# A change to a kernel

A Trainium2 kernel in raw Bass. Each change is traced through the code before it is run; then its result is given, and at the end why.

## The inputs

From the reference program:

~~~python
kernel_name = 'mk_prb_d1_jaxref_r8_3a9162'
~~~

The reference program's inputs, by name, type and shape:

~~~text
L0_attn_x: float32 [8, 512, 128]
L0_attn_norm_w: float32 [128]
L0_attn_in_proj_w: float32 [512, 128]
L0_attn_conv_w: float32 [256, 1, 4]
L0_attn_conv_b: float32 [256]
L0_attn_x_proj_w: float32 [40, 256]
L0_attn_dt_proj_w: float32 [256, 8]
L0_attn_dt_proj_b: float32 [256]
L0_attn_A_log: float32 [256, 16]
L0_attn_D_param: float32 [256]
L0_attn_out_proj_w: float32 [128, 256]
L0_ffn_w_router: float32 [8, 128]
L0_ffn_w_gate: float32 [8, 128, 352]
L0_ffn_w_up: float32 [8, 128, 352]
L0_ffn_w_down: float32 [8, 352, 128]
~~~

## The kernel

This version passes the check below. Parts that the changes do not touch are left out, as marked.

~~~python
import numpy as np
import concourse.bass as bass
from concourse import mybir
from contextlib import ExitStack
FP32 = mybir.dt.float32
BF16 = mybir.dt.bfloat16
ALU = mybir.AluOpType
ACT = mybir.ActivationFunctionType
AX = mybir.AxisListType
def build(nc, x, norm_w, w_in, conv_w, conv_b, x_proj, x_proj_r, dt_proj, dt_b, a_log, d_par, w_out,
          w_router, w_gate, w_up, w_down, ident, rank8, before, steps, pick, x_slots, y_slots, out):
    P = 128
    NB, T, H = 8, 512, 128
    TT = T // P
    NT = NB * TT
    NH = 2
    C = NH * P
    S = 16
    K = conv_w.shape[0]
    R = dt_proj.shape[0]
    E, F = w_gate.shape[0], w_gate.shape[2]
    FC = [(f, min(128, F - f)) for f in range(0, F, 128)]
    NJ = 72
    assert NJ * P >= 2 * NT * P + E * (P - 1) and x_slots.shape[0] == NJ * P
    MB = NJ // (NB - 2)
    KB = 96
    ND = 4
    NG = 4
    LN_EPS = 1e-5
    RMS_EPS = float(np.finfo(np.float32).eps)
    ST_LN, ST_RMS, ST_NORM, ST_TOP, ST_SEL, ST_SLOT, ST_TILE = 7, 15, 20, 33, 34, 55, 59
    ctx = ExitStack()
    with ctx:
        def sb(name, shape, dt=FP32):
            return ctx.enter_context(nc.sbuf_tensor(name, shape, dt))
        def sem(name):
            return ctx.enter_context(nc.semaphore(name))
        id_sb = sb("id_sb", [P, P])
# ... lines 39 to 52 left out
        wg_sb = sb("wg_sb", [P, E, F])
        wu_sb = sb("wu_sb", [P, E, F])
        wd_sb = sb("wd_sb", [P, E, 3, H])
# ... lines 56 to 78 left out
        texp = sb("texp", [1, NJ], mybir.dt.int32)
        acc = x_sb
        xs = [sb(f"xs{i}", [P, H]) for i in range(2)]
        xT = sb("xT", [P, P])
        th = sb("th", [P, F])
        ga = sb("ga", [P, F])
        hid = sb("hid", [P, F])
        hidT = sb("hidT", [P, len(FC), P])
        ys = [sb(f"ys{i}", [P, H]) for i in range(2)]
# ... lines 88 to 91 left out
        b_row = [sb(f"b_row{i}", [KB, T], BF16) for i in range(2)]
        b_rem = sb("b_rem", [KB, T])
        b_mid = sb("b_mid", [KB, T], BF16)
        b_all = sb("b_all", [P, 2, T])
        pick_sb = sb("pick_sb", [KB, S])
        pick_bf = sb("pick_bf", [KB, S, P], BF16)
# ... lines 98 to 120 left out
        bank = [ctx.enter_context(nc.psum_tensor(f"bank{i}", [P, 512], FP32)) for i in range(8)]
        DBU = bank[0:2]
        HT = [bank[2 + q][:, :].rearrange("p (a c) -> p a c", a=2) for q in range(2)]
        YB = bank[2:4]
        FB = bank[4:6]
        GB, UB = bank[6], bank[7]
        TB = (bank[0:2], bank[6:8])
        names = """in_small in_taps in_x0 in_x1 in_x2 in_x3 in_moe fill w_scaled ones xn_c rk_mm scat xs_in0 xs_in1 xt_mm xt_rdy th_rdy ga_rdy hid_rdy hq_mm hq_rdy dn_mm ys_rdy ys_out0 ys_out1 gat0 gat1 gat2 gat3 comb dbuT_a sp_corr a_ready stats_bn st rms_rt xn_w xh_w xn_pe xnT_a xnT_c xh_pe xhT_c
                   lgmm lg_c rt exp_rt rt_p x_pad acc_w g_mm u_mm
                   bb_mm bb_cp dbu_p pick_rdy pick_dve br_mm br_hi br_rem br_mid br_rdy dbu_rdy da_rdy h_rdy ht_rdy y_acc
# ... lines 131 to 133 left out
        BEGIN = {"o_mm": 1, "hid_rdy": 1, "hq_rdy": 1, "dn_mm": 1, "u_mm": 1, "ga_rdy": 1, "hq_mm": 1, "ys_rdy": 1,
                 "ys_out0": 16, "ys_out1": 16, "xh_pe": 2, "xn_pe": 2, "xnT_a": 2, "xhT_c": 2, "lgmm": 2 * TT, "bb_cp": 2, "dbu_p": 4}
        def begin(eng, *mine):
            for name in mine:
                eng.sem_inc(s[name], BEGIN[name])
        def wait(eng, name, val):
            val = val + BEGIN.get(name, 0)
            if isinstance(val, int) and val <= 0:
                return
            eng.wait_ge(s[name], val)
        MOE = [k for k in range(S) if k % 4 != 3]
        assert len(MOE) == MB and MB % 2 == 0
        def tile_of(b, k):
            return (b - 1) * MB + sum(m < k for m in MOE)
        def par_of(k):
            return sum(m < k for m in MOE) % 2
        def half_of(b, k):
            return (b - 1) * (MB // 2) + sum(m < k for m in MOE) // 2
        MSTEPS = (NB - 2) * S
        Z_STEP = {8: 1, 9: 0}
# ... lines 154 to 156 left out
        SMALL = 16 * 16
        NX, XT = 4, NT // 4
        zblk = g_sb[:, 0, 0:P]
        @block.sync
        def _(sp):
# ... lines 162 to 165 left out
            sp.wait_ge(s["in_small"], SMALL)
            sp.wait_ge(s[f"in_x{NX - 1}"], 16)
            sp.dma_start(x_slots.rearrange("(p a) h -> p (a h)", p=P).rearrange("p (r c) -> p r c", c=P),
                         zblk[:, :].unsqueeze(1).to_broadcast([P, NJ, P])).then_inc(s["fill"], 16)
            sp.dma_start(wg_sb[:, :, :], w_gate.rearrange("e h f -> h e f")).then_inc(s["in_moe"], 16)
            sp.dma_start(wu_sb[:, :, :], w_up.rearrange("e h f -> h e f")).then_inc(s["in_moe"], 16)
            for c, (f0, fn) in enumerate(FC):
                sp.dma_start(wd_sb[0:fn, :, c, :], w_down[:, f0:f0 + fn, :].rearrange("e f h -> f e h")).then_inc(s["in_moe"], 16)
            def load(j, q):
                wait(sp, "xt_mm", j - 1)
                sp.dma_start(xs[q][:, :], x_slots[bass.ds(j * P, P), :]).then_inc(s[f"xs_in{q}"], 16)
            def store(j, q):
                wait(sp, "ys_rdy", j + 1)
                sp.dma_start(y_slots[bass.ds(j * P, P), :], ys[q][:, :]).then_inc(s[f"ys_out{q}"], 16)
            sp.wait_ge(s["scat"], 16 * 2 * NT)
            load(0, 0)
            load(1, 1)
            store(0, 0)
            with sp.Fori(1, NJ // 2) as i:
                load(2 * i, 0)
                store(2 * i - 1, 1)
                load(2 * i + 1, 1)
                store(2 * i, 0)
            store(NJ - 1, 1)
            for b in range(NB):
                if b < NB - 1:
                    sp.wait_ge(s["comb"], 2 * TT * (b + 1))
                else:
                    sp.wait_ge(s["o_rdy"], NB)
                sp.dma_start(out_v[:, b * TT:(b + 1) * TT, :], acc[:, b * TT:(b + 1) * TT, :]).then_inc(s["o_out"], 16)
            sp.wait_ge(s["o_out"], 16 * NB)
        def remainder(eng, ops, b):
            eng.wait_ge(s["sp_corr"], b + 1)
            ops.tensor_tensor(sp_m[:, :, :], sp_m[:, :, :], sp_y[:, :, :], ALU.subtract).then_inc(s["sp_rem"], 1)
        def softplus(eng, ops, b, q):
            eng.wait_ge(s["sp_rem"], b + 1)
            eng.wait_ge(s["sp_ln"], b + 1)
            wait(eng, "da_rdy", 2 * S * (b - 1))
            ops.tensor_tensor(delta[q][:, :, :], sp_l[:, :, :], sp_m[:, :, :], ALU.add).then_inc(s["delta_rdy"], 1)
        def input_scale(eng, ops, b, q):
            eng.wait_ge(s["delta_rdy"], b + 1)
            if not isinstance(b, int):
                eng.wait_ge(s["dut_mm"], 2)
            ops.tensor_tensor(du[q][:, :, :], delta[q][:, :, :], u_sb[q][:, :, :], ALU.mult).then_inc(s["du_rdy"], 1)
        @block.scalar
        def _(act):
# ... lines 212 to 224 left out
            def turned(b, q):
                bn, bh = TB[q]
                wait(act, "xn_pe", b + 1)
                wait(act, "lgmm", TT * (b - 1))
                nc.scalar.activation(xnT_st[q], bn[:, :], ACT.Copy).then_inc(s["xnT_a"], 1)
                wait(act, "xh_pe", b + 1)
                nc.scalar.activation(xhT[:, bass.ds(b, 1), K - 1:], bh[:, :], ACT.Copy).then_inc(s["xhT_c"], 1)
            turned(0, 0)
            turned(1, 1)
            act.wait_ge(s["wdt_mm"], 1)
            nc.scalar.activation(wdt_sb[:, :, :].rearrange("p a c -> p (a c)"), bank[3][:, :], ACT.Copy).then_inc(s["wdt_rdy"], 1)
            with act.Fori(1, NB // 2) as j:
                turned(2 * j, 0)
# ... lines 238 to 240 left out
            def decay(b, q, k, halves=(0, 1)):
                n = b * S + k
                for hf in halves:
                    wait(act, "h_rdy", 2 * (n - ND) + hf + 1)
                    if k == 0 and hf == 0:
                        act.wait_ge(s["delta_rdy"], b + 1)
                    nc.scalar.activation(da[k % ND][:, hf, :], delta[q][:, hf, :], ACT.Exp,
                                         scale=a_sb[:, hf, k:k + 1]).then_inc(s["da_rdy"], 1)
            def scaled(b, k):
                q = b % 2
                if b == 0:
                    wait(act, "dbu_rdy", 2 * (k - 1))
                    if k == 0:
                        act.wait_ge(s["dut_rdy"], 2)
                elif k < 4:
                    act.wait_ge(s["h_rdy"], 2 * (b * S + k - 1))
                    act.wait_ge(s["dut_rdy"], 4)
                else:
                    act.wait_ge(s["dbu_rdy"], 2 * (S + k - 3))
                for t in range(TT):
                    last = nc.scalar.activation(dbuT[k % 2][:, t, :], duT[:, t, :], ACT.Copy,
                                                scale=bc_sb[q][:, t, k:k + 1])
                last.then_inc(s["dbuT_a"], 1)
            def input_turned(i):
                for c in range(2):
                    act.wait_ge(s["dut_mm"], 2 * i + c + 1)
                    nc.scalar.activation(duT[:, 2 * c:2 * c + 2, :], FB[1 - c][:, :].rearrange("p (a c) -> p a c", a=2),
                                         ACT.Copy).then_inc(s["dut_rdy"], 1)
            def b_copy(b, k):
                m = (b - 1) * S + k
                act.wait_ge(s["bb_mm"], m + 1)
                wait(act, "dbu_p", 2 * (m - 1))
                nc.scalar.activation(b_all[:, k % 2, :], DBU[k % 2][:, :], ACT.Copy).then_inc(s["bb_cp"], 1)
            def step(b, q, k, more, moe, edge):
                ahead = (b, q, k + 2) if k + 2 < S else (b + 1, 1 - q, k + 2 - S) if more else None
                after_front = k in (4, 6, 7, 8)
                if moe and after_front:
                    experts_in(b, k)
                if not edge:
                    b_copy(ahead[0], ahead[2])
                if ahead:
                    decay(*ahead)
                if moe and not after_front:
                    experts_in(b, k)
                if edge and k == 0 and not more:
                    wait(act, "dbu_p", 2 * (MSTEPS + 2))
                    input_turned(1)
                if edge and k + 1 < S and (more or k > 0):
                    scaled(b, k + 1)
                if k in Z_STEP:
                    z_gate(b, k)
                if moe:
                    experts_out(b, k)
                if more:
                    front(b + 1, 1 - q, k)
            def z_gate(b, k):
                i, hf = k - 8, Z_STEP[k]
                if i == 0:
                    wait(act, "g_rdy", 2 * b)
                act.wait_ge(s["z_mm"], 2 * b + i + 1)
                nc.scalar.activation(zs_sb[:, hf, :], FB[hf][:, :], ACT.Tanh, scale=0.5).then_inc(s["z_th"], 1)
            def experts_in(b, k):
                j, here, prev = tile_of(b, k), k in MOE, k - 1 in MOE
                if prev:
                    wait(act, "hq_mm", j)
                    wait(act, "dn_mm", j - 1)
                    nc.scalar.activation(hidT[:, :, :].rearrange("p c t -> p (c t)"), GB[:, 0:len(FC) * P],
                                         ACT.Copy).then_inc(s["hq_rdy"], 1)
                if here:
                    act.wait_ge(s["xt_mm"], j + 1)
                    wait(act, "u_mm", j)
                    nc.scalar.activation(xT[:, :], UB[:, 0:P], ACT.Copy).then_inc(s["xt_rdy"], 1)
            def experts_out(b, k):
                j, here, prev = tile_of(b, k), k in MOE, k - 1 in MOE
                if prev:
                    q = 1 - par_of(k) if here else par_of(k - 1)
                    wait(act, "dn_mm", j)
                    wait(act, f"ys_out{q}", 16 * half_of(b, k - 1))
                    nc.scalar.activation(ys[q][:, :], UB[:, 0:H], ACT.Copy).then_inc(s["ys_rdy"], 1)
                if here:
                    act.wait_ge(s["g_mm"], j + 1)
                    wait(act, "ga_rdy", j)
                    nc.scalar.activation(th[:, :], GB[:, 0:F], ACT.Tanh, scale=0.5).then_inc(s["th_rdy"], 1)
            def front(b, q, k):
                if k == 3:
                    wait(act, "g_sum", 2 * (b - 1))
                    wait(act, "du_rdy", b - 1)
                    for hf in range(NH):
                        act.wait_ge(s["xc_mm"], 2 * b + hf + 1)
                        nc.scalar.activation(u_sb[q][:, hf, :], FB[hf][:, :], ACT.Silu,
                                             bias=cb_sb[:, hf:hf + 1]).then_inc(s["u_rdy"], 1)
                if k in (5, 6):
                    hf = k - 5
                    if hf == 0:
                        wait(act, "delta_rdy", b)
                    act.wait_ge(s["v_mm"], 2 * b + hf + 1)
                    nc.scalar.activation(sp_m[:, hf, :], FB[hf][:, :], ACT.Relu, bias=dtb_sb[:, hf:hf + 1])
                    nc.scalar.activation(sp_y[:, hf, :], FB[hf][:, :], ACT.Abs,
                                         bias=dtb_sb[:, hf:hf + 1]).then_inc(s["v_out"], 1)
                    act.wait_ge(s["v_out"], 2 * b + hf + 1)
                    nc.scalar.activation(sp_y[:, hf, :], sp_y[:, hf, :], ACT.Exp, scale=-1.0).then_inc(s["sp_exp"], 1)
                if k == 7:
                    act.wait_ge(s["bc_mm"], b + 1)
                    nc.scalar.activation(bc_sb[q][:, :, :], FB[0][:, 0:TT * 2 * S].rearrange("p (t c) -> p t c", t=TT),
                                         ACT.Copy).then_inc(s["bc_rdy"], 1)
                    act.wait_ge(s["sp_w"], b + 1)
                    nc.scalar.activation(sp_l[:, :, :], sp_d[:, :, :], ACT.Ln).then_inc(s["sp_ln"], 1)
                if k == 11:
                    act.wait_ge(s["br_mm"], b)
                    nc.scalar.activation(b_row[q][:, :], FB[0][0:KB, :], ACT.Copy).then_inc(s["br_hi"], 1)
                if k == 13:
                    act.wait_ge(s["br_rem"], b)
                    nc.scalar.activation(b_row[q][32:64, :], b_rem[32:64, :], ACT.Copy)
                    nc.scalar.activation(b_mid[64:96, :], b_rem[64:96, :], ACT.Copy).then_inc(s["br_mid"], 1)
            for k in range(9):
                front(0, 0, k)
# ... lines 357 to 359 left out
            scaled(0, 0)
            for k in range(S):
                step(0, 0, k, True, False, True)
            b_copy(1, 0)
            b_copy(1, 1)
            with act.Fori(0, (NB - 2) // 2) as j:
                for k in range(S):
# ... lines 367 to 372 left out
        def _(pool):
            begin(pool, "dbu_p")
            with nc.allow_non_contiguous_dma(reason="taps over all partitions"):
                pool.dma_start(cw_sb[:, :, :].rearrange("p k c -> p (k c)"),
                               conv_w.rearrange("(a k) c -> a (k c)", a=1).to_broadcast([P, K * C])).then_inc(s["in_taps"], 16)
            nc.gpsimd.memset(xhT[:, :, 0:K - 1], 0.0).then_inc(s["x_pad"], 1)
            nc.gpsimd.memset(xb_sb[:, :, :], 0.0).then_inc(s["pick_rdy"], 1)
            nc.gpsimd.memset(ones_sb[:, :], 1.0).then_inc(s["ones"], 1)
            nc.gpsimd.memset(zero_sb[:, :], 0.0).then_inc(s["ones"], 1)
            nc.gpsimd.memset(zblk, 0.0).then_inc(s["ones"], 1)
            pool.wait_ge(s["in_small"], SMALL)
            pool.wait_ge(s["in_taps"], 16)
# ... lines 385 to 395 left out
            with pool.Fori(0, NB) as b:
                pool.wait_ge(s["xn_w"], b * TT + TT)
                nc.gpsimd.tensor_tensor(acc[:, bass.ds(b * TT, TT), :], x_sb[:, bass.ds(b * TT, TT), :],
                                        xn_all[:, bass.ds(b * TT, TT), :], ALU.add).then_inc(s["acc_w"], 1)
            def scaled(b, q, k):
                m, n = (b - 1) * S + k, b * S + k
                if k == 0:
                    pool.wait_ge(s["du_rdy"], b + 1)
                wait(pool, "bb_cp", m + 1)
                pool.wait_ge(s["h_rdy"], 2 * (n - 1))
                for hf in range(NH):
                    nc.gpsimd.tensor_tensor(dbu[k % 2][:, hf, :], du[q][:, hf, :], b_all[:, k % 2, :],
                                            ALU.mult).then_inc(s["dbu_p"], 1)
            def step(b, q, k, more, back, edge):
                if not edge:
                    if k + 1 < S:
                        scaled(b, q, k + 1)
                    else:
                        scaled(b + 1, 1 - q, 0)
                elif not more and k == 0:
                    scaled(b, q, 1)
                if back and k == 2:
                    gate(b - 1, 1 - q)
                if more:
                    front(b + 1, 1 - q, k)
            def gate(b, q):
                for hf in range(NH):
                    pool.wait_ge(s["g_sum"], 2 * b + hf + 1)
                    if hf == 0:
                        pool.wait_ge(s["z_rdy"], 2 * b + 2)
                    nc.gpsimd.tensor_tensor(g_sb[:, hf, :], g_sb[:, hf, :], zs_sb[:, hf, :], ALU.mult).then_inc(s["g_rdy"], 1)
            def front(b, q, k):
                if k == 9:
                    remainder(pool, nc.gpsimd, b)
                if k == 10:
                    softplus(pool, nc.gpsimd, b, q)
                if k == 11:
                    input_scale(pool, nc.gpsimd, b, q)
            def scatter(n0, n1):
                for n in range(n0, n1):
                    for c in range(2):
                        nc.gpsimd.indirect_dma_start(x_slots, bass.IndirectOffsetOnAxis(ap=slot[:, c, n:n + 1], axis=0),
                                                     xn_all[:, n, :], None).then_inc(s["scat"], 16)
            def gather(n):
                wait(pool, "comb", 2 * (n - NG + 1))
                for c in range(2):
                    nc.gpsimd.indirect_dma_start(yg[:, n % NG, c, :], None, y_slots,
                                                 bass.IndirectOffsetOnAxis(ap=slot[:, c, n:n + 1], axis=0)).then_inc(s[f"gat{n % NG}"], 16)
            pool.wait_ge(s["st"], ST_SLOT)
            pool.wait_ge(s["fill"], 16)
            scatter(0, NT)
            pool.wait_ge(s["dbu_rdy"], 2 * S)
            scaled(1, 1, 0)
            with pool.Fori(0, (NB - 2) // 2) as j:
                for k in range(S):
                    step(2 * j + 1, 1, k, True, True, False)
                for k in range(S):
                    step(2 * j + 2, 0, k, True, True, False)
            wait(pool, "ys_out0", 16 * NJ // 2)
            wait(pool, "ys_out1", 16 * NJ // 2)
            pool.wait_ge(s["sp_rem"], NB)
            for k in range(S):
# ... lines 458 to 462 left out
        def _(dve):
            begin(dve, "hid_rdy", "ga_rdy")
            cnt = [0]
            def st(ins):
                cnt[0] += 1
                ins.then_inc(s["st"], 1)
                dve.wait_ge(s["st"], cnt[0])
# ... lines 470 to 476 left out
            def inverse_root(dst, roots):
                dve.wait_ge(s["rms_rt"], roots)
                st(nc.vector.reciprocal(dst[:, :], root[:, :]))
                st(nc.vector.tensor_tensor(a[:, :], dst[:, :], dst[:, :], ALU.mult))
                st(nc.vector.tensor_tensor(a[:, :], a[:, :], v1[:, :], ALU.mult))
                st(nc.vector.tensor_scalar(a[:, :], a[:, :], -0.5, 1.5, ALU.mult, ALU.add))
                st(nc.vector.tensor_tensor(dst[:, :], dst[:, :], a[:, :], ALU.mult))
# ... lines 484 to 497 left out
            def norm(b, q):
                for t in range(TT):
                    i = b * TT + t
                    nc.vector.tensor_scalar(xn_all[:, bass.ds(i, 1), :], x_sb[:, bass.ds(i, 1), :], mean[:, bass.ds(i, 1)],
                                            rstd[:, bass.ds(i, 1)], ALU.subtract, ALU.mult).then_inc(s["xn_w"], 1)
                wait(dve, "xh_pe", b - 1)
                for t in range(TT):
                    i = b * TT + t
                    dve.wait_ge(s["xn_w"], i + 1)
                    nc.vector.tensor_scalar(xh_st[q][:, t, :], xn_all[:, bass.ds(i, 1), :], rms[:, bass.ds(i, 1)], None,
                                            ALU.mult).then_inc(s["xh_w"], 1)
# ... lines 509 to 511 left out
            dve.wait_ge(s["in_small"], SMALL)
            nc.vector.tensor_copy(pick_bf[:, :, :], pick_sb[:, :].unsqueeze(2).to_broadcast([KB, S, P])).then_inc(s["pick_dve"], 1)
            wait(dve, "lgmm", NT)
            bcast = lambda v: v[:, :].unsqueeze(2).to_broadcast([P, NT, E])
# ... lines 516 to 566 left out
            def scans(b, k):
                n = b * S + k
                first, last = isinstance(b, int) and b == 0, isinstance(b, int) and b == NB - 1
                for hf in range(NH):
                    dve.wait_ge(s["da_rdy"], 2 * n + hf + 1)
                    if first or last and k > 1:
                        dve.wait_ge(s["dbu_rdy"], 2 * (k if first else S + k - 2) + hf + 1)
                        inp = DBU[hf][:, :]
                    else:
                        wait(dve, "dbu_p", 2 * (n - S) + hf + 1)
                        inp = dbu[k % 2][:, hf, :]
                    if hf == 0:
                        wait(dve, "ht_rdy", 2 * (n - 1))
                    nc.vector.tensor_tensor_scan(h_sb[k % 2][:, hf, :], da[k % ND][:, hf, :], inp, 0.0,
                                                 ALU.mult, ALU.add).then_inc(s["h_rdy"], 1)
            def sums(b, q, k):
                n = b * S + k
                for t in range(TT):
                    if t % 2 == 0:
                        dve.wait_ge(s["ht_rdy"], 2 * n + t // 2 + 1)
                    ct = bc_sb[q][:, t, S + k:S + k + 1]
                    if k == 0:
                        if t == 0:
                            wait(dve, "yb_mm", 2 * b)
                        nc.vector.tensor_scalar(y_sb[:, t, :], HT[t // 2][:, t % 2, :], ct, None,
                                                ALU.mult).then_inc(s["y_acc"], 1)
                    else:
                        dve.wait_ge(s["y_acc"], TT * (n - 1) + t + 1)
                        nc.vector.scalar_tensor_tensor(y_sb[:, t, :], HT[t // 2][:, t % 2, :], ct, y_sb[:, t, :],
                                                       ALU.mult, ALU.add).then_inc(s["y_acc"], 1)
            def skip(b, q):
                wait(dve, "o_mm", b)
                for hf in range(NH):
                    dve.wait_ge(s["yb_mm"], 2 * b + hf + 1)
                    nc.vector.scalar_tensor_tensor(g_sb[:, hf, :], u_sb[q][:, hf, :], d_sb[:, hf:hf + 1], YB[hf][:, :],
                                                   ALU.mult, ALU.add).then_inc(s["g_sum"], 1)
            def store(b):
                wait(dve, "o_mm", b + 1)
                a_b = acc[:, bass.ds(b * TT, TT), :]
                nc.vector.tensor_tensor(a_b, GB[:, :].rearrange("p (t c) -> p t c", t=TT), a_b,
                                        ALU.add).then_inc(s["o_rdy"], 1)
            def experts(b, k):
                j = tile_of(b, k)
                dve.wait_ge(s["th_rdy"], j + 1)
                wait(dve, "hid_rdy", j)
                nc.vector.scalar_tensor_tensor(ga[:, :], th[:, :], 1.0, GB[:, 0:F], ALU.add, ALU.mult).then_inc(s["ga_rdy"], 1)
                wait(dve, "ga_rdy", j + 1)
                wait(dve, "u_mm", j + 1)
                wait(dve, "hq_mm", j)
                nc.vector.tensor_tensor(hid[:, :], ga[:, :], UB[:, 0:F], ALU.mult).then_inc(s["hid_rdy"], 1)
            def combine(n):
                dve.wait_ge(s[f"gat{n % NG}"], 32 * (n // NG + 1))
                if n < NT - TT:
                    dve.wait_ge(s["o_rdy"], n // TT + 1)
                for c, p in enumerate((p1, p2)):
                    if c:
                        dve.wait_ge(s["comb"], 2 * n + 1)
                    nc.vector.scalar_tensor_tensor(acc[:, n, :], yg[:, n % NG, c, :], p[:, n:n + 1], acc[:, n, :],
                                                   ALU.mult, ALU.add).then_inc(s["comb"], 1)
            def soft(b):
                dve.wait_ge(s["sp_exp"], 2 * b + 2)
                nc.vector.tensor_scalar(sp_d[:, :, :], sp_y[:, :, :], 1.0, None, ALU.add).then_inc(s["sp_w"], 1)
                dve.wait_ge(s["sp_w"], b + 1)
                nc.vector.scalar_tensor_tensor(sp_y[:, :, :], sp_d[:, :, :], -1.0, sp_y[:, :, :], ALU.add,
                                               ALU.subtract).then_inc(s["sp_corr"], 1)
            def step(b, q, k, more, back, moe):
                scans(b, k)
                if moe and k - 1 in MOE:
                    experts(b, k - 1)
                if back and k == 1:
                    skip(b - 1, 1 - q)
                if back and k == 4:
                    store(b - 1)
                if k > 0:
                    sums(b, q, k - 1)
                elif back:
                    sums(b - 1, 1 - q, S - 1)
                if more and k == 7:
                    soft(b + 1)
                if k in Z_STEP:
                    z_gate(b, k)
                if more and k in (12, 13):
                    b_rest(b + 1, 1 - q, k)
                if isinstance(b, int) and b == 0:
                    if k == 9:
                        remainder(dve, nc.vector, 1)
                    if k == 10:
                        softplus(dve, nc.vector, 1, 1)
                    if k == 11:
                        input_scale(dve, nc.vector, 1, 1)
                if not more and k > 0:
                    combine(2 * k - 2)
                    combine(2 * k - 1)
            def b_rest(b, q, k):
                if k == 12:
                    dve.wait_ge(s["br_hi"], b)
                    nc.vector.tensor_tensor(b_rem[:, :], FB[0][0:KB, :], b_row[q][:, :], ALU.subtract).then_inc(s["br_rem"], 1)
                else:
                    dve.wait_ge(s["br_mid"], b)
                    nc.vector.tensor_tensor(b_row[q][64:96, :], b_rem[64:96, :], b_mid[64:96, :],
                                            ALU.subtract).then_inc(s["br_rdy"], 1)
            def z_gate(b, k):
                i, hf = k - 8, Z_STEP[k]
                dve.wait_ge(s["z_th"], 2 * b + i + 1)
                nc.vector.scalar_tensor_tensor(zs_sb[:, hf, :], zs_sb[:, hf, :], 1.0, FB[hf][:, :], ALU.add,
                                               ALU.mult).then_inc(s["z_rdy"], 1)
# ... lines 673 to 692 left out
        def _(pe):
            begin(pe, "o_mm", "dn_mm", "u_mm", "hq_mm", "xh_pe", "xn_pe", "lgmm")
            MM = nc.tensor.matmul
            pe.wait_ge(s["in_small"], SMALL)
            def turn(b, q):
# ... lines 698 to 711 left out
                for t in range(TT):
                    MM(bank[2][:, bass.ds((b * TT + t) * E, E)], xnT_st[q][:, t * P:(t + 1) * P], wr_sb[:, :],
                       start=True, stop=True).then_inc(s["lgmm"], 1)
            turn(0, 0)
            turn(1, 1)
# ... lines 717 to 721 left out
            def dbu_turn(b, k):
                n = b * S + k
                pe.wait_ge(s["dbuT_a"], k + 1 if b == 0 else S + k - 1)
                if b > 0 and k == 2:
                    wait(pe, "bb_cp", MSTEPS + 2)
                for hf in range(NH):
                    wait(pe, "h_rdy", 2 * (n - 1) + hf + 1)
                    for t in range(TT):
                        last = nc.tensor.transpose(DBU[hf][:, t * P:(t + 1) * P], dbuT[k % 2][:, t, hf * P:(hf + 1) * P], id_sb[:, :])
                    last.then_inc(s["dbu_rdy"], 1)
            def b_spread(b, q, k):
                m = (b - 1) * S + k
                if k == 0:
                    pe.wait_ge(s["br_rdy"], b)
                wait(pe, "bb_cp", m - 1)
                MM(DBU[k % 2][:, :], pick_bf[:, k, :], b_row[q][:, :], start=True, stop=True).then_inc(s["bb_mm"], 1)
            def input_turn(b, q):
                pe.wait_ge(s["du_rdy"], b + 1)
                pe.wait_ge(s["bc_rdy"], b + 1)
                wait(pe, "z_rdy", 2 * b)
                wait(pe, "br_rem", b)
                for i in range(2):
                    for t in (2 * i, 2 * i + 1):
                        for hf in range(NH):
                            last = nc.tensor.transpose(FB[1 - i][:, (t % 2) * C + hf * P:(t % 2) * C + (hf + 1) * P],
                                                       du[q][:, hf, t * P:(t + 1) * P], id_sb[:, :])
                    last.then_inc(s["dut_mm"], 1)
            def h_turn(b, k, parts=(0, 1)):
                n = b * S + k
                pe.wait_ge(s["h_rdy"], 2 * n + 2)
                if k == 0:
                    wait(pe, "g_sum", 2 * b)
                for i in parts:
                    wait(pe, "y_acc", TT * (n - 1) + 2 * i + 2)
                    for t in (2 * i, 2 * i + 1):
                        for hf in range(NH):
                            last = nc.tensor.transpose(HT[i][:, t % 2, hf * P:(hf + 1) * P], h_sb[k % 2][:, hf, t * P:(t + 1) * P], id_sb[:, :])
                    last.then_inc(s["ht_rdy"], 1)
            TAPS = {0: ((0, 0), (0, 1), (0, 2)), 1: ((0, 3), (1, 0)), 2: ((1, 1), (1, 2), (1, 3))}
            def front(b, q, k):
                for hf, tap in TAPS.get(k, ()):
                    if hf == 0 and tap == 0 and (not isinstance(b, int) or b > 0):
                        if isinstance(b, int):
                            pe.wait_ge(s["dut_rdy"], 2)
                        else:
                            pe.wait_ge(s["br_rem"], b - 1)
                    last = MM(FB[hf][:, :], wk_sb[:, tap, hf * P:(hf + 1) * P], xhT[:, bass.ds(b, 1), tap:tap + T],
                              start=(tap == 0), stop=(tap == K - 1))
                    if tap == K - 1:
                        last.then_inc(s["xc_mm"], 1)
                if k in (4, 5):
                    hf = k - 4
                    if hf == 0:
                        pe.wait_ge(s["u_rdy"], 2 * b + 2)
                        pe.wait_ge(s["wdt_rdy"], 1)
                    for c in range(NH):
                        last = MM(FB[hf][:, :], wdt_sb[:, c, hf * P:(hf + 1) * P], u_sb[q][:, c, :], start=(c == 0), stop=(c == 1))
                    last.then_inc(s["v_mm"], 1)
                if k == 7:
                    pe.wait_ge(s["v_out"], 2 * b + 1)
                    for t in range(TT):
                        for hf in range(NH):
                            last = MM(FB[0][:, t * 2 * S:(t + 1) * 2 * S], u_sb[q][:, hf, t * P:(t + 1) * P], xp_sb[:, hf, R:],
                                      start=(hf == 0), stop=(hf == 1))
                    last.then_inc(s["bc_mm"], 1)
                if k == 10:
                    wait(pe, "z_rdy", 2 * b)
                    for hf in range(NH):
                        last = MM(FB[0][0:KB, :], xb_sb[:, hf, :], u_sb[q][:, hf, :], start=(hf == 0), stop=(hf == 1))
                    last.then_inc(s["br_mm"], 1)
            def z_mm(b, k, more):
                hf = Z_STEP[k + 1]
                if more:
                    if hf:
                        pe.wait_ge(s["v_out"], 2 * b + 4)
                    else:
                        pe.wait_ge(s["bc_rdy"], b + 2)
                else:
                    pe.wait_ge(s["dut_rdy"], 4)
                MM(FB[hf][:, :], wz_sb[:, hf * P:(hf + 1) * P], xhT[:, bass.ds(b, 1), K - 1:], start=True,
                   stop=True).then_inc(s["z_mm"], 1)
            def y_turn(b):
                pe.wait_ge(s["y_acc"], TT * S * (b + 1))
                for hf in range(NH):
                    for t in range(TT):
                        last = nc.tensor.transpose(YB[hf][:, t * P:(t + 1) * P], y_sb[:, t, hf * P:(hf + 1) * P], id_sb[:, :])
                    last.then_inc(s["yb_mm"], 1)
            def project(b):
                pe.wait_ge(s["g_rdy"], 2 * b + 2)
                for t in range(TT):
                    for hf in range(NH):
                        last = MM(GB[:, t * H:(t + 1) * H], g_sb[:, hf, t * P:(t + 1) * P], wo_sb[:, hf, :],
                                  start=(hf == 0), stop=(hf == 1))
                last.then_inc(s["o_mm"], 1)
            def hidden_turn(j):
                wait(pe, "hid_rdy", j)
                for c, (f0, fn) in enumerate(FC):
                    last = nc.tensor.transpose(GB[0:fn, c * P:(c + 1) * P], hid[:, f0:f0 + fn], id_sb[:, :])
                last.then_inc(s["hq_mm"], 1)
            def slots_turn(b, k):
                j, q = tile_of(b, k), par_of(k)
                pe.wait_ge(s[f"xs_in{q}"], 16 * (half_of(b, k) + 1))
                wait(pe, "hid_rdy", j)
                if k - 1 not in MOE:
                    wait(pe, "ys_rdy", j)
                nc.tensor.transpose(UB[:, 0:P], xs[q][:, :], id_sb[:, :]).then_inc(s["xt_mm"], 1)
            def expert(j):
                return nc.tensor.value_load(texp[0:1, bass.ds(j, 1)], min_val=0, max_val=E - 1)
            def down(j, e, here):
                wait(pe, "hq_rdy", j)
                if here:
                    pe.wait_ge(s["xt_rdy"], j + 1)
                for c, (f0, fn) in enumerate(FC):
                    last = MM(UB[:, 0:H], hidT[0:fn, c, :], wd_sb[0:fn, bass.ds(e, 1), c, :], start=(c == 0),
                              stop=(c == len(FC) - 1))
                last.then_inc(s["dn_mm"], 1)
            def gate_up(j, e):
                pe.wait_ge(s["xt_rdy"], j + 1)
                wait(pe, "hq_rdy", j)
                MM(GB[:, 0:F], xT[:, :], wg_sb[:, bass.ds(e, 1), :], start=True, stop=True).then_inc(s["g_mm"], 1)
                wait(pe, "ys_rdy", j)
                MM(UB[:, 0:F], xT[:, :], wu_sb[:, bass.ds(e, 1), :], start=True, stop=True).then_inc(s["u_mm"], 1)
            def step(b, q, k, more, back, moe, edge, e_prev):
                here, prev = moe and k in MOE, moe and k - 1 in MOE
                j = tile_of(b, k)
                e_here = expert(j) if here else None
                h_at = (b, k - 1) if k > 0 else (b - 1, S - 1) if back else None
                if back and k == 1:
                    h_at = None
                if not edge:
                    b_spread(b if k + 2 < S else b + 1, q if k + 2 < S else 1 - q, (k + 2) % S)
                elif back and k == 0:
                    input_turn(b, q)
                elif k > 1 or not back:
                    dbu_turn(b, k)
                if back and k == 1:
                    y_turn(b - 1)
                if h_at:
                    h_turn(*h_at, (0,))
                if here:
                    slots_turn(b, k)
                if prev:
                    hidden_turn(j)
                if h_at:
                    h_turn(*h_at, (1,))
                if prev and not here:
                    down(j, e_prev, here)
                if more and k != 4:
                    front(b + 1, 1 - q, k)
                if k + 1 in Z_STEP:
                    z_mm(b, k, more)
                if prev and here:
                    down(j, e_prev, here)
                if back and k == 1:
                    h_turn(b, 0)
                if back and k == 3:
                    project(b - 1)
                if here:
                    if k == 4:
                        pe.wait_ge(s["o_rdy"], b)
                    gate_up(j, e_here)
                if more and k == 4:
                    front(b + 1, 1 - q, k)
                return e_here
            def batch(b, q, more, back, moe, edge):
                e = None
                for k in range(S):
                    e = step(b, q, k, more, back, moe, edge, e)
# ... lines 890 to 892 left out
            for k in range(8):
                front(0, 0, k)
                if k == 5:
                    pe.wait_ge(s["st"], ST_SEL)
                    pe.wait_ge(s["ones"], 1)
                    sel_v = sel[:, :, :].rearrange("p n e -> p (n e)")
                    MM(bank[2][:, 0:NT * E], before_sb[:, :], sel_v, start=True, stop=True).then_inc(s["rk_mm"], 1)
                    MM(bank[2][:, NT * E:2 * NT * E], ones_sb[:, :], sel_v, start=True, stop=True).then_inc(s["rk_mm"], 1)
            input_turn(0, 0)
            pe.wait_ge(s["st"], ST_TILE)
            batch(0, 0, True, False, False, True)
            pe.wait_ge(s["h_rdy"], 2 * S)
            pe.wait_ge(s["pick_dve"], 1)
            b_spread(1, 1, 0)
            b_spread(1, 1, 1)
            pe.wait_ge(s["in_moe"], 16 * (2 + len(FC)))
            with pe.Fori(0, (NB - 2) // 2) as j:
                batch(2 * j + 1, 1, True, True, True, False)
# ... lines 911 to 915 left out
_IN = ["x", "norm_w", "w_in", "conv_w", "conv_b", "x_proj", "x_proj_r", "dt_proj", "dt_b", "a_log", "d_par", "w_out",
       "w_router", "w_gate", "w_up", "w_down", "ident", "rank8", "before", "steps", "pick"]
def kernel(L0_attn_x, L0_attn_norm_w, L0_attn_in_proj_w, L0_attn_conv_w, L0_attn_conv_b, L0_attn_x_proj_w,
# ... lines 919 to 922 left out
    def halves(a):
        a = np.asarray(a)
        return a.reshape(2, 128, -1).transpose(1, 0, 2)
    arrays = {
# ... lines 927 to 943 left out
        "rank8": np.tile(8.0 - np.arange(8, dtype=np.float32), (128, 1)),
        "before": np.triu(np.ones((128, 128), np.float32), 1),
        "steps": np.tile(np.concatenate([128 * np.arange(32), np.arange(72)]).astype(np.float32), (128, 1)),
    }
    arrays["pick"] = np.tile(np.eye(32, 16, dtype=np.float32), (3, 1))
    nc = bacc.Bacc("TRN2", target_bir_lowering=False, num_devices=1)
    sent, args = {}, []
    for name in _IN:
        a = np.ascontiguousarray(arrays[name])
        sent[f"in_{name}"] = a
        args.append(nc.dram_tensor(f"in_{name}", a.shape, mybir.dt.from_np(a.dtype), kind="ExternalInput").ap())
    out = nc.dram_tensor("out", (4096, 128), FP32, kind="ExternalOutput").ap()
    x_slots = nc.dram_tensor("x_slots", (72 * 128, 128), FP32, kind="Internal").ap()
    y_slots = nc.dram_tensor("y_slots", (72 * 128, 128), FP32, kind="Internal").ap()
    build(nc, *args, x_slots, y_slots, out)
    r = run_bass_kernel_spmd(nc, [sent], core_ids=[0])
    return r.results[0]["out"].reshape(8, 512, 128)
~~~

## The check

Each version is built for the chip and then run in the instruction-level simulator with its race detector on. The run must end, and the outputs must be finite and agree with the reference within bounds. A version can fail by a data race, a semaphore race, a deadlock, NaN or inf, wrong values, a read of memory that it has not written, or a refusal by the build. The simulator fills memory that was never written with NaN and refuses most reads of bytes that still belong to an earlier tile.

## Change 1, to the kernel above

~~~diff
--- before.py
+++ after.py
@@ -21,7 +21,7 @@
     E, F = w_gate.shape[0], w_gate.shape[2]
     FC = [(f, min(128, F - f)) for f in range(0, F, 128)]
     NJ = 72
-    assert NJ * P >= 2 * NT * P + E * (P - 1) and x_slots.shape[0] == NJ * P
+    assert NJ * P >= 2 * NT * P + E * (P - 1) and x_slots.shape[0] == (NJ + 1) * P
     MB = NJ // (NB - 2)
     KB = 96
     ND = 4
@@ -79,7 +79,7 @@
         texp = sb("texp", [1, NJ], mybir.dt.int32)
         acc = x_sb
         xs = [sb(f"xs{i}", [P, H]) for i in range(2)]
-        xT = sb("xT", [P, P])
+        xT = [sb(f"xT{i}", [P, P]) for i in range(2)]
         th = sb("th", [P, F])
         ga = sb("ga", [P, F])
         hid = sb("hid", [P, F])
@@ -124,6 +124,8 @@
         YB = bank[2:4]
         FB = bank[4:6]
         GB, UB = bank[6], bank[7]
+        XB = bank[1]
+        XO = len(FC) * P
         TB = (bank[0:2], bank[6:8])
         names = """in_small in_taps in_x0 in_x1 in_x2 in_x3 in_moe fill w_scaled ones xn_c rk_mm scat xs_in0 xs_in1 xt_mm xt_rdy th_rdy ga_rdy hid_rdy hq_mm hq_rdy dn_mm ys_rdy ys_out0 ys_out1 gat0 gat1 gat2 gat3 comb dbuT_a sp_corr a_ready stats_bn st rms_rt xn_w xh_w xn_pe xnT_a xnT_c xh_pe xhT_c
                    lgmm lg_c rt exp_rt rt_p x_pad acc_w g_mm u_mm
@@ -166,7 +168,7 @@
             sp.wait_ge(s["in_small"], SMALL)
             sp.wait_ge(s[f"in_x{NX - 1}"], 16)
             sp.dma_start(x_slots.rearrange("(p a) h -> p (a h)", p=P).rearrange("p (r c) -> p r c", c=P),
-                         zblk[:, :].unsqueeze(1).to_broadcast([P, NJ, P])).then_inc(s["fill"], 16)
+                         zblk[:, :].unsqueeze(1).to_broadcast([P, NJ + 1, P])).then_inc(s["fill"], 16)
             sp.dma_start(wg_sb[:, :, :], w_gate.rearrange("e h f -> h e f")).then_inc(s["in_moe"], 16)
             sp.dma_start(wu_sb[:, :, :], w_up.rearrange("e h f -> h e f")).then_inc(s["in_moe"], 16)
             for c, (f0, fn) in enumerate(FC):
@@ -180,12 +182,13 @@
             sp.wait_ge(s["scat"], 16 * 2 * NT)
             load(0, 0)
             load(1, 1)
-            store(0, 0)
             with sp.Fori(1, NJ // 2) as i:
                 load(2 * i, 0)
+                store(2 * i - 2, 0)
+                load(2 * i + 1, 1)
                 store(2 * i - 1, 1)
-                load(2 * i + 1, 1)
-                store(2 * i, 0)
+            load(NJ, 0)
+            store(NJ - 2, 0)
             store(NJ - 1, 1)
             for b in range(NB):
                 if b < NB - 1:
@@ -270,18 +273,15 @@
                 m = (b - 1) * S + k
                 act.wait_ge(s["bb_mm"], m + 1)
                 wait(act, "dbu_p", 2 * (m - 1))
-                nc.scalar.activation(b_all[:, k % 2, :], DBU[k % 2][:, :], ACT.Copy).then_inc(s["bb_cp"], 1)
+                nc.scalar.activation(b_all[:, k % 2, :], DBU[0][:, :], ACT.Copy).then_inc(s["bb_cp"], 1)
             def step(b, q, k, more, moe, edge):
                 ahead = (b, q, k + 2) if k + 2 < S else (b + 1, 1 - q, k + 2 - S) if more else None
-                after_front = k in (4, 6, 7, 8)
-                if moe and after_front:
-                    experts_in(b, k)
                 if not edge:
                     b_copy(ahead[0], ahead[2])
+                if moe and k in MOE:
+                    slots_out(b, k)
                 if ahead:
                     decay(*ahead)
-                if moe and not after_front:
-                    experts_in(b, k)
                 if edge and k == 0 and not more:
                     wait(act, "dbu_p", 2 * (MSTEPS + 2))
                     input_turned(1)
@@ -299,28 +299,25 @@
                     wait(act, "g_rdy", 2 * b)
                 act.wait_ge(s["z_mm"], 2 * b + i + 1)
                 nc.scalar.activation(zs_sb[:, hf, :], FB[hf][:, :], ACT.Tanh, scale=0.5).then_inc(s["z_th"], 1)
-            def experts_in(b, k):
-                j, here, prev = tile_of(b, k), k in MOE, k - 1 in MOE
-                if prev:
-                    wait(act, "hq_mm", j)
-                    wait(act, "dn_mm", j - 1)
-                    nc.scalar.activation(hidT[:, :, :].rearrange("p c t -> p (c t)"), GB[:, 0:len(FC) * P],
-                                         ACT.Copy).then_inc(s["hq_rdy"], 1)
-                if here:
-                    act.wait_ge(s["xt_mm"], j + 1)
-                    wait(act, "u_mm", j)
-                    nc.scalar.activation(xT[:, :], UB[:, 0:P], ACT.Copy).then_inc(s["xt_rdy"], 1)
+            def slots_out(b, k):
+                j, q = tile_of(b, k) + 1, 1 - par_of(k)
+                act.wait_ge(s["xt_mm"], j + 1)
+                nc.scalar.activation(xT[q][:, :], XB[:, XO:XO + P], ACT.Copy).then_inc(s["xt_rdy"], 1)
             def experts_out(b, k):
                 j, here, prev = tile_of(b, k), k in MOE, k - 1 in MOE
-                if prev:
-                    q = 1 - par_of(k) if here else par_of(k - 1)
-                    wait(act, "dn_mm", j)
-                    wait(act, f"ys_out{q}", 16 * half_of(b, k - 1))
-                    nc.scalar.activation(ys[q][:, :], UB[:, 0:H], ACT.Copy).then_inc(s["ys_rdy"], 1)
                 if here:
                     act.wait_ge(s["g_mm"], j + 1)
                     wait(act, "ga_rdy", j)
                     nc.scalar.activation(th[:, :], GB[:, 0:F], ACT.Tanh, scale=0.5).then_inc(s["th_rdy"], 1)
+                if prev:
+                    wait(act, "hq_mm", j)
+                    wait(act, "dn_mm", j - 1)
+                    nc.scalar.activation(hidT[:, :, :].rearrange("p c t -> p (c t)"), XB[:, 0:len(FC) * P],
+                                         ACT.Copy).then_inc(s["hq_rdy"], 1)
+                    q = par_of(k - 1)
+                    wait(act, "dn_mm", j)
+                    wait(act, f"ys_out{q}", 16 * half_of(b, k - 1))
+                    nc.scalar.activation(ys[q][:, :], XB[:, 0:H], ACT.Copy).then_inc(s["ys_rdy"], 1)
             def front(b, q, k):
                 if k == 3:
                     wait(act, "g_sum", 2 * (b - 1))
@@ -360,6 +357,8 @@
             scaled(0, 0)
             for k in range(S):
                 step(0, 0, k, True, False, True)
+            act.wait_ge(s["xt_mm"], 1)
+            nc.scalar.activation(xT[0][:, :], XB[:, XO:XO + P], ACT.Copy).then_inc(s["xt_rdy"], 1)
             b_copy(1, 0)
             b_copy(1, 1)
             with act.Fori(0, (NB - 2) // 2) as j:
@@ -631,8 +630,6 @@
                                                ALU.subtract).then_inc(s["sp_corr"], 1)
             def step(b, q, k, more, back, moe):
                 scans(b, k)
-                if moe and k - 1 in MOE:
-                    experts(b, k - 1)
                 if back and k == 1:
                     skip(b - 1, 1 - q)
                 if back and k == 4:
@@ -641,6 +638,8 @@
                     sums(b, q, k - 1)
                 elif back:
                     sums(b - 1, 1 - q, S - 1)
+                if moe and k in MOE:
+                    experts(b, k)
                 if more and k == 7:
                     soft(b + 1)
                 if k in Z_STEP:
@@ -723,6 +722,7 @@
                 n = b * S + k
                 pe.wait_ge(s["dbuT_a"], k + 1 if b == 0 else S + k - 1)
                 if b > 0 and k == 2:
+                    wait(pe, "ys_rdy", NJ)
                     wait(pe, "bb_cp", MSTEPS + 2)
                 for hf in range(NH):
                     wait(pe, "h_rdy", 2 * (n - 1) + hf + 1)
@@ -733,8 +733,8 @@
                 m = (b - 1) * S + k
                 if k == 0:
                     pe.wait_ge(s["br_rdy"], b)
-                wait(pe, "bb_cp", m - 1)
-                MM(DBU[k % 2][:, :], pick_bf[:, k, :], b_row[q][:, :], start=True, stop=True).then_inc(s["bb_mm"], 1)
+                wait(pe, "bb_cp", m)
+                MM(DBU[0][:, :], pick_bf[:, k, :], b_row[q][:, :], start=True, stop=True).then_inc(s["bb_mm"], 1)
             def input_turn(b, q):
                 pe.wait_ge(s["du_rdy"], b + 1)
                 pe.wait_ge(s["bc_rdy"], b + 1)
@@ -816,31 +816,26 @@
             def hidden_turn(j):
                 wait(pe, "hid_rdy", j)
                 for c, (f0, fn) in enumerate(FC):
-                    last = nc.tensor.transpose(GB[0:fn, c * P:(c + 1) * P], hid[:, f0:f0 + fn], id_sb[:, :])
+                    last = nc.tensor.transpose(XB[0:fn, c * P:(c + 1) * P], hid[:, f0:f0 + fn], id_sb[:, :])
                 last.then_inc(s["hq_mm"], 1)
-            def slots_turn(b, k):
-                j, q = tile_of(b, k), par_of(k)
-                pe.wait_ge(s[f"xs_in{q}"], 16 * (half_of(b, k) + 1))
-                wait(pe, "hid_rdy", j)
-                if k - 1 not in MOE:
-                    wait(pe, "ys_rdy", j)
-                nc.tensor.transpose(UB[:, 0:P], xs[q][:, :], id_sb[:, :]).then_inc(s["xt_mm"], 1)
+            def slots_turn(j, q, half):
+                pe.wait_ge(s[f"xs_in{q}"], 16 * (half + 1))
+                nc.tensor.transpose(XB[:, XO:XO + P], xs[q][:, :], id_sb[:, :]).then_inc(s["xt_mm"], 1)
             def expert(j):
                 return nc.tensor.value_load(texp[0:1, bass.ds(j, 1)], min_val=0, max_val=E - 1)
-            def down(j, e, here):
+            def down(j, e):
                 wait(pe, "hq_rdy", j)
-                if here:
-                    pe.wait_ge(s["xt_rdy"], j + 1)
                 for c, (f0, fn) in enumerate(FC):
-                    last = MM(UB[:, 0:H], hidT[0:fn, c, :], wd_sb[0:fn, bass.ds(e, 1), c, :], start=(c == 0),
+                    last = MM(XB[:, 0:H], hidT[0:fn, c, :], wd_sb[0:fn, bass.ds(e, 1), c, :], start=(c == 0),
                               stop=(c == len(FC) - 1))
                 last.then_inc(s["dn_mm"], 1)
-            def gate_up(j, e):
+            def gate(j, q, e):
                 pe.wait_ge(s["xt_rdy"], j + 1)
-                wait(pe, "hq_rdy", j)
-                MM(GB[:, 0:F], xT[:, :], wg_sb[:, bass.ds(e, 1), :], start=True, stop=True).then_inc(s["g_mm"], 1)
-                wait(pe, "ys_rdy", j)
-                MM(UB[:, 0:F], xT[:, :], wu_sb[:, bass.ds(e, 1), :], start=True, stop=True).then_inc(s["u_mm"], 1)
+                wait(pe, "ga_rdy", j)
+                MM(GB[:, 0:F], xT[q][:, :], wg_sb[:, bass.ds(e, 1), :], start=True, stop=True).then_inc(s["g_mm"], 1)
+            def up(j, q, e):
+                wait(pe, "hid_rdy", j)
+                MM(UB[:, 0:F], xT[q][:, :], wu_sb[:, bass.ds(e, 1), :], start=True, stop=True).then_inc(s["u_mm"], 1)
             def step(b, q, k, more, back, moe, edge, e_prev):
                 here, prev = moe and k in MOE, moe and k - 1 in MOE
                 j = tile_of(b, k)
@@ -859,27 +854,34 @@
                 if h_at:
                     h_turn(*h_at, (0,))
                 if here:
-                    slots_turn(b, k)
-                if prev:
-                    hidden_turn(j)
+                    wait(pe, "ys_rdy", j - 1 if prev else j)
+                    slots_turn(j + 1, 1 - par_of(k), half_of(b, k) + par_of(k))
                 if h_at:
                     h_turn(*h_at, (1,))
+                if here:
+                    if k == 4:
+                        pe.wait_ge(s["o_rdy"], b)
+                    gate(j, par_of(k), e_here)
+                if prev:
+                    if here:
+                        pe.wait_ge(s["xt_rdy"], j + 2)
+                    else:
+                        wait(pe, "ys_rdy", j - 1)
+                    hidden_turn(j)
+                if here:
+                    up(j, par_of(k), e_here)
+                if back and k == 1:
+                    h_turn(b, 0)
                 if prev and not here:
-                    down(j, e_prev, here)
+                    down(j, e_prev)
                 if more and k != 4:
                     front(b + 1, 1 - q, k)
                 if k + 1 in Z_STEP:
                     z_mm(b, k, more)
-                if prev and here:
-                    down(j, e_prev, here)
-                if back and k == 1:
-                    h_turn(b, 0)
                 if back and k == 3:
                     project(b - 1)
-                if here:
-                    if k == 4:
-                        pe.wait_ge(s["o_rdy"], b)
-                    gate_up(j, e_here)
+                if prev and here:
+                    down(j, e_prev)
                 if more and k == 4:
                     front(b + 1, 1 - q, k)
                 return e_here
@@ -903,6 +905,7 @@
             batch(0, 0, True, False, False, True)
             pe.wait_ge(s["h_rdy"], 2 * S)
             pe.wait_ge(s["pick_dve"], 1)
+            slots_turn(0, 0, 0)
             b_spread(1, 1, 0)
             b_spread(1, 1, 1)
             pe.wait_ge(s["in_moe"], 16 * (2 + len(FC)))
@@ -953,7 +956,7 @@
         sent[f"in_{name}"] = a
         args.append(nc.dram_tensor(f"in_{name}", a.shape, mybir.dt.from_np(a.dtype), kind="ExternalInput").ap())
     out = nc.dram_tensor("out", (4096, 128), FP32, kind="ExternalOutput").ap()
-    x_slots = nc.dram_tensor("x_slots", (72 * 128, 128), FP32, kind="Internal").ap()
+    x_slots = nc.dram_tensor("x_slots", (73 * 128, 128), FP32, kind="Internal").ap()
     y_slots = nc.dram_tensor("y_slots", (72 * 128, 128), FP32, kind="Internal").ap()
     build(nc, *args, x_slots, y_slots, out)
     r = run_bass_kernel_spmd(nc, [sent], core_ids=[0])
~~~

### Trace

1. The hunks, in order.
- Assert: `x_slots` must have (NJ+1)*P = 9344 rows.
- `xT` becomes two SBUF tiles.
- `XB = bank[1]`. `wd_sb` has 3 chunks, so with three FC entries `XO` = 384.
- The fill covers 73 blocks.
- SP: loads run one tile further ahead, `load(NJ, 0)` is added, stores move later.
- ACT `b_copy` reads only `DBU[0]`. `experts_in` goes, `slots_out` comes after `b_copy`, and `experts_out` takes the hidT and ys copies from XB.
- ACT prologue: copy of tile 0 into `xT[0]`.
- DVE: `experts(b, k)` for the same step, after `sums`.
- PE: `dbu_turn` gains a `ys_rdy` wait, `b_spread` uses one bank, and `hidden_turn`, `slots_turn` and `down` move to XB. `gate_up` is split and the step reordered. `slots_turn(0, 0, 0)` comes before the loop.
- DRAM `x_slots` has 73*128 rows.

2. Fill and extra load. With p=128, a=73, which matches the `NJ + 1` broadcast. `load(72, 0)` reads rows 9216..9343, in bounds and zero-filled. Loads on xs0 are tiles 0,2..72, which is 37. The last `slots_turn` at j=71 (par 1, half_of 35) waits `16 * (35 + 1 + 1)` = 592 = 16*37. The counts agree.

3. Can SP block PE? `load(2i, 0)` stands behind `store(2i-3, 1)`, which needs the ys of tile 2i-3. PE wants tile 2i in the step of tile j=2i-1 and has itself waited for the ys of j-2 = 2i-3. The odd case, `load(2i+1)` behind `store(2i-2)`, is the same distance. No cycle.

4. `b_spread` on one bank. `bb_cp` begins at 2, and copy m brings it to m+3. `wait(pe, "bb_cp", m)` needs m+2, so copy m-1 is done. The last spread is m=97, after which `bb_cp` is 100; `dbu_turn` at k=2 waits 96+2+2 = 100. Closed by that line.

5. Bank 1 at the edges. Before `slots_turn(0, 0, 0)`, PE waits `h_rdy` 32, so all batch 0 scans have read DBU. At the end `wait(pe, "ys_rdy", NJ)` needs 73, which is 1 plus 72 tiles, so the last read of XB by ACT is over before `DBU[1]` is rewritten.

6. GB, UB and SBUF reuse. `gate` waits `ga_rdy` j+1, so GB of tile j-1 is read. `up` waits `hid_rdy` j+1, so UB is read. `project` at k=3 follows `hidden_turn` in that step, whose `hid_rdy` wait covers GB of the k=2 tile. `gate` at k=4 waits `o_rdy`. `xT[q]` of tile j+1 overwrites tile j-1, whose `up` precedes the `slots_turn(j+1)` that ACT waits for in `xt_mm`; the Trainium skill states that matmuls complete in program order. Closed.

7. XB inside a step with `here` and `prev` (k=1, 2, 5, 6, ...). PE writes XO:XO+P for tile j+1, then `pe.wait_ge(s["xt_rdy"], j + 2)` covers ACT's read, then `hidden_turn`. `down` waits `hq_rdy` j+1, so the hidT read is done. The next write to XB waits on `ys_rdy` for the last `down`. All closed for these k.

8. XB after a step with `here` but not `prev` (k=0, 4, 8, 12). There `slots_turn(j+1)` runs and the branch `if prev:` holding the `xt_rdy` j+2 wait is skipped. `gate(j)` waits only `xt_rdy` j+1, which is tile j. Does anything in the next step wait for ACT's read of tile j+1 before `slots_turn(j+2)` overwrites the same 384:512 columns? Take b=1, k=0, j=0: PE writes tile 1 (`xt_mm` 2), and ACT should read it and raise `xt_rdy` to 2. At k=1, j=1, PE passes these before writing tile 2:
- `b_spread(1, 1, 3)`: `bb_cp` >= 5, met by the copy of m=2. ACT makes that copy in its step 0 by `b_copy`, which stands before `slots_out`. It does not cover the read.
- `y_turn(0)`: `y_acc` 64, from `sums(0, 0, 15)` in DVE step 0, before `experts(1, 0)`, so it does not pass through `th_rdy`.
- `h_at` is None.
- `wait(pe, "ys_rdy", 0)`: value 1, already held.
- `xs_in0` >= 32: `load(2, 0)` waits `xt_mm` >= 1, given by tile 0.
None depends on `xt_rdy` 2. The wait that does, `gate(1)`, stands after the write.

9. Do tails of PE step 0 help? `up(0)` waits `hid_rdy` 1. The step 0 `front` waits `br_rem`, raised in an earlier batch's work. Neither follows `slots_out(1, 0)`.

10. The middle trip k=4 to k=5. `b_spread` of k=7 waits for the copy of k=6, again the ACT instruction before `slots_out(b, 4)`. `h_turn(b, 4, (0,))` waits for scan 4 and for the first sums of k=3, both in DVE step 4 before `experts(b, 4)`. Scan 4 needs the decay made in ACT step 2. `front` at k=4 waits `u_rdy` from ACT step 3. At k=8, `z_mm` waits `bc_rdy` from ACT step 7. At k=12 nothing later is waited for. The gap recurs at every first tile of a group of three.

11. The prologue differs. The copy into `xT[0]` precedes `b_copy(1, 0)`, and PE step 0 waits `bb_cp` 4, so tile 0's read is covered. In the loop the order of copy and slot read is the reverse, which confirms step 8.

12. Consequence. PE writes bank 1, all 128 partitions, columns 384:512, while ACT may still be reading those bytes. The Trainium skill's page on PSUM says a TensorE write and a ScalarE read on one bank and quadrant must be kept apart by semaphores, and that the hardware does not arbitrate.

13. Liveness. At k=1 the sums of k=0 need `h_turn(b, 0)`, which follows `up`. `up` needs only the hid of the earlier tile, and `hidden_turn` needs `slots_out` of the same ACT step, whose inputs are already issued. `down` comes after `front` and `z_mm`, whose ACT inputs come from earlier steps. No cycle appears.

14. Weighing. Bounds, counts and the other bank hand-overs close. The unordered pair is `slots_turn(j+2)` against ACT's read in `slots_out` for tile j+1, first at b=1, k=1. It exists in the dependencies on every run, though a quick ACT might leave the values right. The forecast is a data race on bank 1.

Verdict before the run: it fails with a data race (chance of passing: 14 in 100).

### Result

The version failed with a data race.

~~~text
PsumBankConflict: PSUM bank conflict (core 0): PE WRITE(bank1) and the earlier Activation READ(bank1) both use PSUM bank 1, partitions 0-31, and nothing orders them: the earlier instruction is Activation instruction #169 and engine PE is only synchronized with Activation instructions through #168.
Prior Instruction I-463 : ACT Activation wait:S[xt_mm]>=R[Activation_tmp_460] out=[dt.float32@xT1_set:[[128, 128], [1, 128]]] in=[dt.float32@bank1_set+384:[[512, 128], [1, 128]], 0, 1, 0] func=ActivationFunctionType.Copy  update:S[xt_rdy]++1
Current Instruction I-6085 :  PE Matmult wait:S[xs_in0]>=R[PE_tmp_6082] out=[dt.float32@bank1_set+384:[[512, 128], [1, 128]]] in=[dt.float32@id_sb_set:[[128, 128], [1, 128]], dt.float32@xs0_set:[[128, 128], [1, 128]]] start_tensor_calc=True stop_tensor_calc=True is_transpose=True tile_size=(128, 128) tile_position=(0, 0)  update:S[xt_mm]++1
~~~

## Trying a fix

Step 8 found this fault. PE WRITE(bank1), I-6085, is `slots_turn(j + 1, ...)` from `xs0`; the earlier Activation READ, I-463 (instruction #169), is `slots_out` filling `xT1`. PE is ordered only through #168. A repair can give PE that read's `xt_rdy` count before its next slot transpose.

~~~diff
--- before.py
+++ after.py
@@ -856,4 +856,5 @@
                 if here:
                     wait(pe, "ys_rdy", j - 1 if prev else j)
+                    pe.wait_ge(s["xt_rdy"], j + 1)
                     slots_turn(j + 1, 1 - par_of(k), half_of(b, k) + par_of(k))
                 if h_at:
~~~

`xt_rdy` starts at 0 and the copy of tile j raises it to j + 1, so the added wait puts every earlier slot read before the write of tile j + 1. ACT makes that copy in its previous MoE step, or in the prologue for tile 0, from a transpose already issued, so no cycle should arise. The hand-overs of hidT and ys stay closed by `ys_rdy` and `hq_rdy`. The main risk is a second fault in left-out lines. Chance of passing: 88 in 100.

The patched version passed the check.

The run confirms that the patched version passes the check; it was not run on a chip. The patch cures the fault and keeps the tile run ahead. It gives up only PE's freedom to refill before ACT's read, and makes the same `xt_rdy` wait in `gate` redundant. Moving the `xt_rdy` j+2 wait from `if prev:` to every `here` step would be another place; no run tested it.

## Why change 1 failed

The rule that decides is in the Trainium skill's PSUM page: accesses by two engines to one bank and quadrant must be ordered by semaphores, since the hardware does not arbitrate. In the passing kernel `gate_up(j, e)` waited `xt_rdy` j+1 in the same step, so each slot read was over before the next `slots_turn`. A chip could report a collision or give tile 1 wrong data (not run).

The trace in hindsight. The forecast was right. Step 8 decided it, and its semaphore values recount correctly. Step 11 named the order of `b_copy` and `slots_out` that the message's two instruction numbers fit.

Step 13 is false in "`down` comes after `front` and `z_mm`": at k=3, 7, 11 and 15 the branch `if prev and not here:` puts it before both. The finding does not depend on it.

The patched version keeps every other hand-over, so its run bears out the closures of steps 2 to 7 and the absence of a deadlock in step 13. The recurrences at k=4, 8 and 12 (step 10) follow from the code; the message names one pair only. No second fault showed.

To carry over. When a PSUM bank is refilled one tile ahead, check at every step kind, the first tile of a group included, that the refill is ordered after the reader engine's read of the previous tile, by that read's count or by one on a later compute instruction or drain of that engine, as `bb_cp` does for tile 0 in step 11. A wait under a branch is executed only in the steps that take the branch, and a wait on an instruction that the reader engine issues before the read does not cover it.
